# A change to a kernel

A Trainium2 kernel in raw Bass. Each change is traced through the code before it is run; then its result is given, and at the end why.

## The kernel

This version passes the check below. Parts that the changes do not touch are left out, as marked.

~~~python
from collections import namedtuple
from contextlib import ExitStack, contextmanager
import concourse.bass as bass
from concourse import mybir
F32 = mybir.dt.float32
BF16 = mybir.dt.bfloat16
I32 = mybir.dt.int32
ALU = mybir.AluOpType
ACT = mybir.ActivationFunctionType
AX_X = mybir.AxisListType.X
P = 128
D = 128
BATCH, T = 16, 256
N = BATCH * T
NT = N // P
QT = T // P
HEADS = 16
# ... lines 18 to 23 left out
DI, DS, DTR, TAPS = 256, 16, 64, 4
# ... lines 25 to 49 left out
def section(nc, title, *names):
    sems = [nc.alloc_semaphore(f"{title}_{n}") for n in names]
    with ExitStack() as ctx:
        def sb(name, shape, dt=F32):
            return ctx.enter_context(nc.sbuf_tensor(f"{title}_{name}", shape, dt))
# ... lines 55 to 59 left out
def setup(nc, g, t, x_in):
    with section(nc, "setup", "filled", "consts") as s, nc.Block() as block:
        @block.sync
        def _(sp):
# ... lines 64 to 68 left out
        def _(pool):
            for b, v in ((g.ident, 0.0), (g.ident_b, 0.0), (g.neg_b, 0.0), (g.ones_b, 1.0), (g.before, 0.0),
                         (g.ones_row, 1.0), (g.zeros, 0.0)):
                nc.gpsimd.memset(b[:], v).then_inc(s.filled, 1)
            nc.gpsimd.memset(g.blank[:], 0.0).then_inc(s.filled, 1)
            nc.gpsimd.memset(g.xn_row[:, :, D:ROW], 0.0).then_inc(s.filled, 1)
            pool.wait_ge(s.filled, 9)
# ... lines 76 to 87 left out
def normalise(nc, g, title, src, dst, dst_t, scale_col=None, bias_col=None, pool_job=None,
# ... lines 89 to 93 left out
    with section(nc, title, "cols_in", "stats_done", "aggr_done", "var_ready", "std_ready", "rstd_step", "xn_ready",
                 "turned", "t_ready", "job_done", "router_in", "router_scaled", "zeroed", "logits_done", "row_in", "r2_step",
                 "r2_sqrt", "xr_ready", "centre_set", "centred", "w_ready", *ROUTE, *MIX) as s:
        W = s.sb("router", [P, max(n_exp, 1)])
# ... lines 98 to 101 left out
        std = s.sb("std", [P, NT])
        rstd = g.rstd
        inv = s.sb("inv", [P, NT])
# ... lines 105 to 113 left out
        job = beside(s, s.sb) if beside else None
# ... lines 115 to 117 left out
        with nc.Block() as block:
            @block.sync
            def _(sp):
# ... lines 121 to 125 left out
                if router is not None:
                    sp.dma_start(W[:], router).then_inc(s.router_in, 16)
# ... lines 128 to 154 left out
            def _(pool):
# ... lines 156 to 160 left out
            def _(dve):
# ... lines 162 to 183 left out
                if router_scale is not None:
                    dve.wait_ge(s.router_in, 32)
                    nc.vector.tensor_scalar(W[:], W[:], wc[:, 0:1], None, ALU.mult).then_inc(s.router_scaled, 1)
# ... lines 187 to 203 left out
            def _(pe):
# ... lines 205 to 249 left out
            def _(act):
                def roots():
                    act.wait_ge(s.var_ready, 1)
                    nc.scalar.activation(std[:], rstd[:], ACT.Sqrt).then_inc(s.std_ready, 1)
# ... lines 254 to 264 left out
                for b in range(NT // G):
                    if raw and b == 2:
                        act.wait_ge(s.centred, 1)
                        nc.scalar.copy(W[:], g.ps[:, LB - 1, 0:n_exp]).then_inc(s.w_ready, 1)
# ... lines 269 to 291 left out
def second_root(nc, dve, step, root, var, std, inv, r2):
# ... lines 293 to 299 left out
    c.step(v.tensor_tensor(r2[:], var[:], inv[:], ALU.mult))
def second_factor(nc, g, dve, step, root, var, std, inv, r2):
    second_variance(nc, g, dve, step, var)
    second_root(nc, dve, step, root, var, std, inv, r2)
def mamba_front(nc, g, t, u, gate_d, delta, bc_d, r, disp, ybuf, scattered, f):
    SHIFTS = ((1, 0), (0, -1), (2, 1), (3, 2))
    AT_COUNT, AT_SIGMOID = 3, 3
    CH = 512
    NCH = N // CH
    W = 2 * DS
    FROM, BESIDE = 6, 5
    GROUP, LAG = 8, 8
    with section(nc, "front", *ROUTE, "xz_ready", "gate_ready", "gate_out0", "gate_out1", "act_done", "biased",
# ... lines 313 to 319 left out
        w_bc = s.sb("w_bc", [P, W])
        w_dt = s.sb("w_dt", [P, DI])
        b_dt = s.sb("b_dt", [P, DC])
        dtx = s.sb("dtx", [P, 2, CH])
        bc = s.sb("bc", [W, 2, CH])
        with ExitStack() as early:
            job = routing(nc, g, s, lambda name, shape, dt=F32: early.enter_context(
                nc.sbuf_tensor(f"route0_{name}", shape, dt)), t, "route0", E0, 2, CAP0, FIRST_MLP0, r, banks=(4, 5),
                scale=r.r2[:])
# ... lines 329 to 338 left out
        def cols(ch):
            return slice(ch * CH, (ch + 1) * CH)
        with nc.Block() as block:
            @block.sync
            def _(sp):
# ... lines 344 to 360 left out
                for ch in range(BESIDE, NCH):
                    store_rows(ch)
                for p in range(2):
                    sp.wait_ge(gate_out[p], BATCH // 2 * 16)
                    sp.wait_ge(bc_out[p], NCH // 2 * 16)
                sp.wait_ge(s.rows_set, 32)
            @block.gpsimd
            def _(pool):
# ... lines 369 to 387 left out
            def _(pe):
                def chunk(ch):
# ... lines 390 to 398 left out
                    nc.tensor.matmul(g.ps[0:W, bc_bank(ch), :], w_bc[:], x, start=True,
# ... lines 400 to 438 left out
            def _(act):
# ... lines 440 to 473 left out
                for ch in range(3, NCH):
# ... lines 475 to 480 left out
                logarithm(NCH - 1)
            @block.vector
            def _(dve):
                def take(ch):
# ... lines 485 to 489 left out
                    nc.vector.tensor_copy(bc[:, ch % 2], g.ps[0:W, bc_bank(ch), :]).then_inc(s.bc_done, 1)
# ... lines 491 to 531 left out
                for ch in range(2, NCH - 1):
# ... lines 533 to 535 left out
                finish(NCH - 1)
def mamba_scan(nc, g, t, u, gate_d, delta, bc_d, disp, ybuf, r, scattered, f):
# ... lines 538 to 543 left out
    RING, HELD, AHEAD, HELD_X = 3, 4, 3, 4
# ... lines 545 to 551 left out
    NGRP = NT // GRP
# ... lines 553 to 558 left out
    with section(nc, "scan", *names, "skip_made", "zeroed", "du_ready", "bu_made",
# ... lines 560 to 568 left out
        hc = s.sb("hc", [P, RING, DC, TT])
# ... lines 570 to 579 left out
        rows_in, stored = s.sems[:NGRP], (s.stored0, s.stored1)
# ... lines 581 to 600 left out
        with nc.Block() as block:
            @block.sync
            def _(sp):
# ... lines 604 to 626 left out
                def load_tokens(e):
                    if e >= HELD_X:
                        sp.wait_ge(stored[e % 2], ((e - HELD_X) // 2 + 1) * CT * 16)
# ... lines 630 to 644 left out
                for q in range(NQ):
# ... lines 646 to 658 left out
                    if q == Q_LOAD:
                        for p in range(2):
                            sp.wait_ge(stored[p], NE // 2 * CT * 16)
# ... lines 662 to 669 left out
            def _(pool):
# ... lines 671 to 674 left out
                def give_back(e, i):
# ... lines 676 to 678 left out
                    pool.indirect_dma_start(ybuf, bass.IndirectOffsetOnAxis(ap=place, axis=0), eyo[:, e % 2, i, :], None,
                                            bounds_check=ybuf.shape[0] - 1, oob_is_err=False).then_inc(stored[e % 2], 16)
# ... lines 681 to 706 left out
            def _(pe):
# ... lines 708 to 714 left out
                def sum_states(q, c):
                    if c == 0:
                        pe.wait_ge(s.hc_ready, q + 1)
                    nc.tensor.matmul(g.ps[:, Y0 + c, :], g.ident[:], hc[:, q % RING, c], start=False,
# ... lines 719 to 808 left out
            def _(act):
# ... lines 810 to 874 left out
            def _(dve):
# ... lines 876 to 882 left out
                def product(q):
                    dve.wait_ge(s.scan_done, q + 1)
                    dve.wait_ge(c_in[q % HELD], (q // HELD + 1) * 16)
                    if q >= RING:
                        dve.wait_ge(s.sum_done, (q - RING + 1) * DC)
                    v.tensor_tensor(hc[:, q % RING], decays(q), c_rows[:, q % HELD, None, :].to_broadcast([P, DC, TT]),
# ... lines 889 to 895 left out
                def take_result(e):
                    dve.wait_ge(s.y_ready, e + 1)
                    if e >= 2:
                        dve.wait_ge(stored[e % 2], e // 2 * CT * 16)
# ... lines 900 to 913 left out
def scatter(nc, pool, done, src, disp, r, top, tiles=range(NT)):
    for i in tiles:
        for k in range(top):
            pool.indirect_dma_start(disp, bass.IndirectOffsetOnAxis(ap=r.scat_i[:, k, i:i + 1], axis=0),
                                    src[:, i, :], None, bounds_check=disp.shape[0] - 1,
# ... lines 919 to 923 left out
def scatter_choice(nc, pool, done, disp, g, r, n):
    k, i = divmod(n, NT)
    pool.indirect_dma_start(disp, bass.IndirectOffsetOnAxis(ap=r.scat_i[:, k, i:i + 1], axis=0), g.xn_row[:, i, :], None,
                            bounds_check=disp.shape[0] - 1, oob_is_err=False).then_inc(done, 16)
def routing(nc, g, s, sb, t, title, n_exp, top, cap, first, r, banks=(1, 2), scale=None):
    E, K = n_exp, top
    LB, (POS, TOT) = 7, banks
    biased = title in ("route0", "route1")
    bias = r.bias if title == "route0" else sb("bias", [P, E])
# ... lines 933 to 963 left out
    def sync(sp):
        if title == "route1":
            sp.dma_start(bias[:], t["f1_gate_b"].to_broadcast([P, E])).then_inc(s.r_in, 16)
    def tensor(pe):
        pe.wait_ge(s.r_chosen, 1)
        ch = chosen[:].rearrange("p t e -> p (t e)")
        nc.tensor.matmul(g.ps[:, POS, 0:NT * E], g.before[:], ch, start=True, stop=True)
        nc.tensor.matmul(g.ps[:, TOT, 0:NT * E], g.ones_b[:], ch, start=True, stop=True).then_inc(s.r_pos, 1)
    def scalar(act):
        act.wait_ge(s.r_shift, 1)
        if title == "route0":
            nc.scalar.activation(val[:, 0, :], sm[:], ACT.Tanh, scale=0.5)
            nc.scalar.activation(val[:, 1, :], sm[:], ACT.Tanh, scale=-0.5).then_inc(s.r_exp, 1)
        else:
            nc.scalar.activation(p[:], lg[:], ACT.Sigmoid if title == "route1" else ACT.Exp
# ... lines 979 to 983 left out
    def vector_choice(dve):
# ... lines 985 to 987 left out
        if title == "route0":
# ... lines 989 to 1002 left out
        if biased:
            c.step(v.tensor_tensor(p[:] if title == "route0" else lg[:], lps, per_expert(bias[:]), ALU.add))
        if title == "route3":
            c.step(v.tensor_reduce(mx[:], lg[:], AX_X, ALU.max))
            c.step(v.tensor_tensor(lg[:], lg[:], per_token(mx[:]), ALU.subtract))
        if title != "route0":
            dve.sem_inc(s.r_shift, 1)
            dve.wait_ge(s.r_exp, 1)
        if title == "route3":
# ... lines 1012 to 1023 left out
        if title == "route0":
# ... lines 1025 to 1032 left out
    def vector_place(dve):
# ... lines 1034 to 1063 left out
        else:
# ... lines 1065 to 1079 left out
            if title == "route0":
# ... lines 1081 to 1108 left out
    job = Names()
    job.sync, job.tensor, job.scalar, job.vector, job.gpsimd = sync, tensor, scalar, vector, gpsimd
    job.vector_choice, job.vector_place = vector_choice, vector_place
    return job
def route_and_mix(nc, g, s, sb, t, r, k, in_done, m_out, later_loads):
    job = routing(nc, g, s, sb, t, "route1", E1, 2, None, 0, r, scale=g.rstd[:])
# ... lines 1115 to 1127 left out
def grouped(nc, g, s, sb, disp, ybuf, r, w13, w2):
# ... lines 1129 to 1137 left out
    stored = (s.stored0, s.stored1)
# ... lines 1139 to 1144 left out
    def sync(sp):
        for j in range(AHEAD1, NJ):
            sp.wait_ge(stored[j % 2], ((j - AHEAD1) // 2 + 1) * 16)
            load_tokens(sp, j)
# ... lines 1149 to 1213 left out
    def vector(dve):
# ... lines 1215 to 1228 left out
        def give(j):
# ... lines 1230 to 1233 left out
            if j >= 2:
                dve.wait_ge(stored[p], j // 2 * 16)
# ... lines 1236 to 1245 left out
    def gpsimd(pool):
        nc.gpsimd.memset(wc[:, :, :, H1:H1_WIDE], 0.0).then_inc(s.pads_set, 1)
        for j in range(NJ):
            pool.wait_ge(s.y_out, j + 1)
            pool.indirect_dma_start(ybuf, bass.IndirectOffsetOnAxis(ap=xin[:, j % AHEAD1, ID:ID + 1].bitcast(I32), axis=0),
                                    yo[:, j % 2, :], None, bounds_check=2 * N - 1,
                                    oob_is_err=False).then_inc(stored[j % 2], 16)
        for p in range(2):
            pool.wait_ge(stored[p], len(range(p, NJ, 2)) * 16)
    job = Names()
    job.sync, job.tensor, job.scalar, job.vector, job.gpsimd = sync, tensor, scalar, vector, gpsimd
    job.first_tokens = first_tokens
    return job
def layer1(nc, g, t, m_out):
    with ExitStack() as c:
        r = Names()
        r.rows_i = c.enter_context(nc.sbuf_tensor("rows1", [P, 2, NT], I32))
        r.scat_i = c.enter_context(nc.sbuf_tensor("places1", [P, 2, NT], I32))
        r.w = c.enter_context(nc.sbuf_tensor("w1", [P, 2, NT], F32))
        r.tile_e = c.enter_context(nc.sbuf_tensor("tile_e", [1, TILES1], I32))
# ... lines 1266 to 1269 left out
        m = c.enter_context(section(nc, "moe1", "scattered", "weights_in"))
        r.scattered, r.weights_in = m.scattered, m.weights_in
        w13 = c.enter_context(nc.sbuf_tensor("grouped_w13", [P, E1, 2 * H1], F32))
        w2 = c.enter_context(nc.sbuf_tensor("grouped_w2", [P, E1, len(H1_CUTS) * D], F32))
# ... lines 1274 to 1291 left out
def layer3(nc, g, t, out):
    with ExitStack() as c:
        r = Names()
        r.rows_i = c.enter_context(nc.sbuf_tensor("rows3", [P, 1, NT], I32))
        r.scat_i = c.enter_context(nc.sbuf_tensor("places3", [P, 1, NT], I32))
        r.w = c.enter_context(nc.sbuf_tensor("w3", [P, 1, NT], F32))
        disp = nc.dram_tensor("disp3", (E3 * CAP3, ROW), F32, kind="Internal").ap()
        ybuf = nc.dram_tensor("ybuf3", (N, D), F32, kind="Internal").ap()
        r.r2 = c.enter_context(nc.sbuf_tensor("factor3", [P, NT], F32))
        r.row = None
        gated_and_experts(nc, g, t, out, disp, ybuf, r)
def gated_and_experts(nc, g, t, out, disp, ybuf, r):
# ... lines 1304 to 1310 left out
    HELD = 3
    GRP = 4
    NGRP = NT // GRP
# ... lines 1314 to 1316 left out
    with section(nc, "gau", *ROUTE, *names, "w_in", "xs_ready", "turned", "xt_ready",
# ... lines 1318 to 1331 left out
        ex_in, ew_in, stored = (s.ex_in0, s.ex_in1, s.ex_in2), (s.ew_in0, s.ew_in1), (s.stored0, s.stored1)
# ... lines 1333 to 1343 left out
        job = routing(nc, g, s, s.sb, t, "route3", E3, 1, CAP3, 0, r, banks=(H_BANK, TY_BANK), scale=g.rstd[:])
        r2 = r.r2
# ... lines 1346 to 1370 left out
        with nc.Block() as block:
            @block.sync
            def _(sp):
# ... lines 1374 to 1376 left out
                def load_tokens(e):
                    if e >= HELD:
                        for p in range(2):
                            sp.wait_ge(stored[p], landed(p, e - HELD + 1))
# ... lines 1381 to 1390 left out
                for p in range(2):
                    sp.wait_ge(stored[p], landed(p, E3))
# ... lines 1393 to 1404 left out
            def _(pool):
# ... lines 1406 to 1411 left out
                for i in range(NT):
                    pool.indirect_dma_start(disp, bass.IndirectOffsetOnAxis(ap=r.scat_i[:, 0, i:i + 1], axis=0),
                                            g.xn_row[:, i, :], None, bounds_check=disp.shape[0] - 1,
# ... lines 1415 to 1417 left out
                for c in range(NC):
                    lo, n = CUTS[c % 2]
                    pool.wait_ge(s.y_out, c + 1)
                    for i in range(n):
                        place = exin[:, c // 2 % HELD, lo + i, ID:ID + 1].bitcast(I32)
                        pool.indirect_dma_start(ybuf, bass.IndirectOffsetOnAxis(ap=place, axis=0), eyo[:, c % 2, i, :],
                                                None, bounds_check=N - 1, oob_is_err=False).then_inc(stored[c % 2], 16)
            @block.tensor
            def _(pe):
# ... lines 1427 to 1554 left out
            def _(act):
                def scaled_rows(b):
# ... lines 1557 to 1560 left out
                    for i in range(QT):
                        tile = b * QT + i
                        ins = nc.scalar.activation(xs[:, b % 4, i, :], g.xn[:, tile, :], ACT.Copy,
                                                   scale=r2[:, tile:tile + 1])
# ... lines 1565 to 1630 left out
            def _(dve):
# ... lines 1632 to 1683 left out
                def take_result(c):
# ... lines 1685 to 1688 left out
                    if c >= 2:
                        dve.wait_ge(stored[c % 2], landed(c % 2, c // 2))
# ... lines 1691 to 1716 left out
                        add(b)
                    take_result(c - 1)
                    for n in combined_at(step):
                        combine(n)
                for n in range(NGRP):
                    if combine_step(n) >= STEPS:
# ... lines 1723 to 1748 stand in the diff
        for ch in range(NCH - PB, NCH):
            chunk_stored(eng, ch)
    def tensor(pe, beside):
        def product(ch, m):
            if not 0 <= ch < NCH:
                return
            if ch >= BANKS:
                pe.wait_ge((s.p_low_q, s.p_low_k)[m], ch - BANKS + 1)
            nc.tensor.matmul(bank(ch, m), w[:, m, :], g.xn_t[:, ch * CH:(ch + 1) * CH], start=True,
                             stop=True).then_inc((s.p_yq, s.p_yk)[m], 1)
        def subtract_high(ch):
            if not 0 <= ch < NCH:
                return
            for m, high, left in ((0, s.p_high_q, s.p_rem_q), (1, s.p_high_k, s.p_rem_k)):
                pe.wait_ge(high, ch + 1)
                nc.tensor.matmul(bank(ch, m), g.neg_b[:], parts[:, ch % PB, HIGH[m]], start=False,
                                 stop=True, skip_group_check=True).then_inc(left, 1)
        def subtract_mid(ch):
            if not 0 <= ch < NCH:
                return
            for m, mid, left in ((0, s.p_mid_q, s.p_last_q), (1, s.p_mid_k, s.p_last_k)):
                pe.wait_ge(mid, ch + 1)
                nc.tensor.matmul(bank(ch, m), g.neg_b[:], parts[:, ch % PB, MID[m]], start=False,
                                 stop=True, skip_group_check=True).then_inc(left, 1)
        pe.wait_ge(s.p_w_in, 64)
        for ch in range(NCH + 2):
# ... lines 1775 to 1778 left out
            if ch >= NCH - 1:
                beside(ch - NCH + 1)
        pe.wait_ge(s.p_low_q, NCH)
        pe.wait_ge(s.p_low_k, NCH)
    def vector(dve, beside):
        def take(ch, ready, part, done):
            if not 0 <= ch < NCH:
                return
            dve.wait_ge(ready, ch + 1)
            if part is HIGH and ch >= PB:
                dve.wait_ge(stored[ch % PB], ch // PB * 32)
            nc.vector.tensor_scalar(parts[:, ch % PB, part[0]], bank(ch, 0), b[:, 0:1], None, ALU.add).then_inc(done, 1)
        dve.wait_ge(s.p_w_in, 64)
        for ch in range(NCH + 2):
            take(ch, s.p_yq, HIGH, s.p_high_q)
            take(ch - 2, s.p_last_q, LOW, s.p_low_q)
            take(ch - 1, s.p_rem_q, MID, s.p_mid_q)
            if ch >= NCH - 1:
                beside(ch - NCH + 1)
    def scalar(act):
        def take(ch, ready, part, done):
            if not 0 <= ch < NCH:
                return
            act.wait_ge(ready, ch + 1)
            if part is HIGH and ch >= PB:
                act.wait_ge(stored[ch % PB], ch // PB * 32)
            nc.scalar.activation(parts[:, ch % PB, part[1]], bank(ch, 1), ACT.Identity, bias=b[:, 1:2]).then_inc(done, 1)
        act.wait_ge(s.p_w_in, 64)
        for ch in range(NCH + 2):
            take(ch - 2, s.p_last_k, LOW, s.p_low_k)
# ... lines 1809 to 1815 stand in the diff
              ybuf=None, r=None, dense=None):
    PAIRS = HEADS // 2
    NP = BATCH * PAIRS
    NG = HEADS // 4
    LEAD = 12
    RING = 4
    BUFS = 4
    KR, KM = 48, 50
    HR = P // 2
    W = 3 * P if causal else 2 * T
# ... lines 1826 to 1829 left out
    FILLS = BUFS + 3
    MID = (6 if moe else 4) * PAIRS
    GRP = 4
    NGRP = NT // GRP
    FIRST_GRP = MID // PAIRS // 2
    NCH = N // 512
# ... lines 1836 to 1840 left out
    if dense:
        names += ["fc_in", "fw_in0", "fw_in1", "f_r2", "f_sqrt", "f_xs", "f_turned", "f_x2", "f_att", "f_xa", "f_up", "f_act",
                  "f_y", "f_yt", "f_z", "f_zb", "f_zg", "f_added"]
    with section(nc, title, *names, *PROJECT, "w_in", "filled", "ones_set", "consts", "biased", "qk_in0", "qk_in1", "qk_in2", "qk_in3",
# ... lines 1845 to 1851 left out
        qs = s.sb("qs", [P, BUFS, PAIRS, T], BF16)
        ks = s.sb("ks", [P, BUFS, PAIRS, T], BF16)
        vx = s.sb("vx", [P, 2, QT, HEADS, P // 4])
        mb = s.sb("mb", [P, 2, PAIRS, 2 * (3 if causal else 2)])
# ... lines 1856 to 1860 left out
        mx_in = (s.mx_in0, s.mx_in1)
        gathered = s.sems[:NGRP]
        p_w = s.sb("p_w", [P, 2, D])
        p_b = s.sb("p_b", [P, 2])
        def weights(sp):
            for i in range(2):
                sp.dma_start(p_w[:, i, :], project[2 * i]).then_inc(s.p_w_in, 16)
                sp.dma_start(p_b[:, i:i + 1], project[2 * i + 1]).then_inc(s.p_w_in, 16)
            for dst, src in ((bo_s, bo), (wv_s, wv), (wo_s, wo), (bv_s, bv)):
                sp.dma_start(dst[:], src).then_inc(s.w_in, 16)
        def load_half(sp, b, half):
            tok, p, at = slice(b * T, (b + 1) * T), b % BUFS, half * HR
            for row, n in ((0, 3), (3, 2), (5, 1)):
                sp.dma_start(qs[at + row * HD:at + (row + n) * HD, p], q_parts[
# ... lines 1875 to 1883 stand in the diff
            nc.gpsimd.memset(mb[:], 0.0).then_inc(s.filled, 1)
            for p in range(2):
                nc.gpsimd.memset(vx[:, p], 0.0).then_inc(s.filled, 1)
            n_consts = 0
            if causal:
                for c in (half_eye, ahead_k, ahead_q):
                    nc.gpsimd.memset(c[:], 0.0).then_inc(s.consts, 1)
# ... lines 1891 to 1897 left out
                        nc.gpsimd.affine_select(out=k, in_=k, compare_op=ALU.is_ge, fill=-1e30, base=h * HR,
                                                pattern=[[-1, P]], channel_multiplier=1).then_inc(s.consts, 1)
                        nc.gpsimd.affine_select(out=q, in_=q, compare_op=ALU.is_ge, fill=-1e30, base=-h * HR,
                                                pattern=[[1, P]], channel_multiplier=-1).then_inc(s.consts, 1)
                        n_consts += 3
                pool.wait_ge(s.consts, n_consts)
            pool.wait_ge(s.filled, FILLS)
# ... lines 1905 to 1921 stand in the diff
            job = moe(s, s.sb)
        if dense:
            job = dense(s, s.sb)
        def m_slot(i):
            return 3 if i < BESIDE else (2 * (i - LEAD) + 1) % 3
        def s_slot(i):
            return 2 * i % 3
        steps = range(-LEAD, NP + PAIRS)
        def top(eng, b):
            eng.wait_ge(s.mt_ready, b + 1)
            for half in range(2):
                eng.dma_start(qs[half * HR + KR:half * HR + KM, b % BUFS],
                              mt[half * 2 * PAIRS:(half + 1) * 2 * PAIRS, b % 2, :]).then_inc(mx_in[b % 2], 16)
        with nc.Block() as block:
            @block.sync
            def _(sp):
                def load(b):
                    if b % 2 == 0:
# ... lines 1940 to 1951 stand in the diff
                        job.first_tokens(sp)
                    if b + BUFS < BATCH:
                        sp.wait_ge(s.s_ready, (b + 1) * PAIRS)
                        load(b + BUFS)
                    if (moe or dense) and (b + 1) * PAIRS == MID:
                        job.sync(sp)
            @block.gpsimd
            def _(pool):
# ... lines 1960 to 1980 left out
                        if j < FIRST_GRP:
                            pool.wait_ge(s.out_done, 2 * j + h + 1)
                        nc.gpsimd.tensor_tensor(g.x[:, tiles, :], g.x[:, tiles, :], result_rows[0][:, tiles, :],
                                                ALU.add).then_inc(s.combined, 1)
                if dense:
                    pool.wait_ge(s.w_in, 64)
                    pool.wait_ge(s.p_low_q, NCH)
                    for i in range(0, NT, 2):
                        nc.gpsimd.tensor_tensor(g.x[:, i:i + 2, :], g.x[:, i:i + 2, :],
                                                bo_s[:, None, :].to_broadcast([P, 2, D]), ALU.add).then_inc(s.biased, 2)
                    job.gpsimd(pool)
                if moe:
                    for n in range(2 * NT):
                        i, (k, tile) = n // 2, divmod(n, NT)
                        if n % 2 == 0:
                            if 1 <= i < NCH:
                                pool.wait_ge(s.p_low_q, i)
                            elif NCH <= i < NCH + LEAD // 3:
                                pool.wait_ge(s.m_taken, 3 * (i - NCH + 1))
                            elif i >= NCH + LEAD // 3:
                                pool.wait_ge(s.p_ready, 2 * (i - NCH - LEAD // 3) + 1)
                        if tile == 0:
                            mark(k)
                        if n == 2 * NCH:
                            pool.wait_ge(s.w_in, 64)
                        pool.indirect_dma_start(disp, bass.IndirectOffsetOnAxis(ap=r.scat_i[:, k, tile:tile + 1], axis=0),
                                                g.xn_row[:, tile, :], None, bounds_check=disp.shape[0] - 1,
                                                oob_is_err=False).then_inc(r.scattered, 16)
                        if 2 * NCH <= n < 2 * NCH + NT:
                            add_bias(n - 2 * NCH)
# ... lines 2011 to 2021 left out
            def _(pe):
                def maximum(i):
                    b, j = divmod(i, PAIRS)
# ... lines 2025 to 2048 left out
                def scores(i):
                    b, j = divmod(i, PAIRS)
                    p = b % BUFS
                    if j == 0:
                        pe.wait_ge(mx_in[b % 2], (b // 2 + 1) * 32)
# ... lines 2054 to 2073 left out
                def values(gi, k):
                    b, jg = divmod(gi, NG)
# ... lines 2076 to 2082 left out
                    for r in range(4):
                        i, half = 2 * gi + r // 2, r % 2
                        ins = nc.tensor.matmul(g.ps[r * 32:(r + 1) * 32, O_BANK, q0:T],
                                               vx[:, b % 2, k, 4 * jg + r, :],
                                               pr[:, i % RING, half, k * T:k * T + T - q0],
# ... lines 2088 to 2090 left out
                def turn_outputs(b, q):
                    pe.wait_ge(s.o_taken, (b + 1) * NG)
# ... lines 2093 to 2098 left out
                    for gi in range(NG):
                        ins = nc.tensor.transpose(g.ps[:, MISC, gi * P:(gi + 1) * P],
                                                  ot[:, b % 2, gi, q * P:(q + 1) * P], g.ident[:])
                    ins.then_inc(s.ot_turned, 1)
                def turn_back(b):
                    pe.wait_ge(s.n_done, 2 * b + 2)
                    for q in range(QT):
                        ins = nc.tensor.transpose(g.ps[:, MISC, q * P:(q + 1) * P], on[:, q, :], g.ident[:])
                    ins.then_inc(s.back_turned, 1)
                def turn_maximum(b):
# ... lines 2109 to 2113 left out
                    for q in range(QT):
                        ins = nc.tensor.matmul(g.ps[0:4 * PAIRS, MISC, q * P:(q + 1) * P],
                                               m2[:, q].rearrange("p g a j -> p (g a j)"), g.ident_b[:],
# ... lines 2117 to 2125 left out
                def project_out(b):
                    pe.wait_ge(s.back_done, b + 1)
                    pe.wait_ge(s.vx_ready, min(b + 3, BATCH))
                    for q in range(QT):
                        ins = nc.tensor.matmul(g.ps[:, MISC, q * D:(q + 1) * D], on_t[:, q * P:(q + 1) * P], wo_s[:],
# ... lines 2131 to 2134 left out
                parts.tensor(pe, maximum)
                for step in steps:
                    b, j = divmod(step, PAIRS)
                    if (moe or dense) and step == MID:
# ... lines 2139 to 2141 left out
                        pe.wait_ge(s.out_done, MID // PAIRS - 1)
# ... lines 2143 to 2145 left out
                    if step + LEAD == PAIRS:
# ... lines 2147 to 2162 left out
            def _(act):
                if dense:
                    job.root(act)
                parts.scalar(act)
                nc.scalar.preload_act_table(ACT.Exp)
                def exponent(i):
                    act.wait_ge(s.s_ready, i + 1)
                    if i >= RING:
                        act.wait_ge(s.pv_done, i // 2 - 1)
                    at = 2 * s_slot(i)
                    nc.scalar.activation(pr[:, i % RING], g.ps[:, at:at + 2, 0:W], ACT.Exp,
                                         scale=scale).then_inc(s.p_ready, 1)
                def take_outputs(gi):
                    act.wait_ge(s.pv_done, gi + 1)
                    nc.scalar.copy(ot[:, gi // NG % 2, gi % NG, :], g.ps[:, O_BANK, 0:T]).then_inc(s.o_taken, 1)
                for step in steps:
                    b, j = divmod(step, PAIRS)
                    if 4 <= step <= NP + 2 and step % 2 == 0:
                        take_outputs(step // 2 - 2)
# ... lines 2182 to 2187 stand in the diff
                        act.wait_ge(s.back_turned, b)
                        nc.scalar.copy(on_t[:], g.ps[:, MISC, 0:T]).then_inc(s.back_done, 1)
                    if 0 <= b + 1 < BATCH and j == TURN:
                        act.wait_ge(s.turned_nm, b + 2)
                        if b >= 1:
                            act.wait_ge(mx_in[(b + 1) % 2], (b - 1) // 2 * 32 + 32)
# ... lines 2194 to 2200 stand in the diff
                if dense:
                    job.variance(dve)
                dve.wait_ge(s.w_in, 64)
                def reduce(i):
                    b, j = divmod(i, PAIRS)
                    dve.wait_ge(s.m_ready, i + 1)
                    at = 2 * m_slot(i)
                    if causal:
                        v.tensor_reduce(mb[:, b % 2, j, :].rearrange("p (g n) -> p g n", g=2),
                                        g.ps[:, at:at + 2, 0:W].rearrange("p g (n k) -> p g n k", k=P),
# ... lines 2211 to 2215 left out
                def split_maximum(b):
                    c = Chain(dve, s.m_step, b * (3 if causal else 1))
                    dve.wait_ge(s.m_taken, (b + 1) * PAIRS)
# ... lines 2219 to 2225 left out
                    c.step(v.tensor_copy(m2[:, :, :, 0, :], found.rearrange("p j g n -> p n g j")))
                    v.tensor_tensor(m2[:, :, :, 1, :], found.rearrange("p j g n -> p n g j"), m2[:, :, :, 0, :],
                                    ALU.subtract).then_inc(s.nm_ready, 1)
                def normal(b, q):
# ... lines 2230 to 2233 left out
                    v.reciprocal(rc[:, q, :], o[:, :, HD]).then_inc(s.r_step, 1)
                    dve.wait_ge(s.r_step, 2 * b + q + 1)
                    v.tensor_tensor(on[:, q, :].rearrange("p (h d) -> p h d", d=HD), o[:, :, 0:HD],
                                    rc[:, q, :, None].to_broadcast([P, HEADS, HD]), ALU.mult).then_inc(s.n_done, 1)
                parts.vector(dve, reduce)
                for step in steps:
                    b, j = divmod(step, PAIRS)
                    if dense and step == 0:
                        job.factor(dve)
                    if (moe or dense) and step == MID:
                        dve.wait_ge(s.out_done, MID // PAIRS - 1)
                        job.vector(dve)
                    if BESIDE <= step + LEAD < NP:
                        reduce(step + LEAD)
                        if (step + LEAD) % PAIRS == PAIRS - 1:
                            split_maximum((step + LEAD) // PAIRS)
                    if b >= 1 and j in (OT0, OT1):
                        normal(b - 1, j - OT0)
                    if 0 <= b + 1 < BATCH and j == VALUES:
                        dve.wait_ge(s.v_ready, b + 2)
                        v.tensor_tensor(vx[:, (b + 1) % 2, :, :, 0:HD],
                                        g.ps[:, MISC, 0:QT * D].rearrange("p (k h d) -> p k h d", k=QT, h=HEADS),
                                        bv_s[:, None, :].to_broadcast([P, QT, D]).rearrange(
                                            "p k (h d) -> p k h d", h=HEADS), ALU.add).then_inc(s.vx_ready, 1)
                    if b >= 1 and j == OUT:
# ... lines 2259 to 2262 left out
                        if dense and step >= MID:
# ... lines 2264 to 2317 left out
    job = Names()
    job.products, job.tensor, job.first, job.last = product, tensor, first, last
    return job
def attn2(nc, g, t, m):
    qp = nc.dram_tensor("q2_parts", (3, D, N), BF16, kind="Internal").ap()
    kp = nc.dram_tensor("k2_parts", (3, D, N), BF16, kind="Internal").ap()
    def prologue(loads, fill):
        normalise(nc, g, "norm2", g.x, g.xn, g.xn_t, prefetch=loads, pool_job=lambda pool, rows_done: fill(pool))
    attention(nc, g, "att2", prologue, (m.wq[:], m.bq[:], t["a2_wk"], t["a2_bk"]), m.wv[:], m.bv[:], t["a2_wo"],
              t["a2_bo"].to_broadcast([P, D]), qp, kp, False, HD ** -0.5,
              dense=lambda s, sb: dense_experts(nc, g, s, sb, t))
def dense_experts(nc, g, s, sb, t):
    MB, RUN = 2, N // 2 // E2
    C = MB * RUN
    CT = C // P
    W2, B1, B2, WN = FC * P, 2 * FC * P, 2 * FC * P + FC, 2 * FC * P + FC + 1
    H_BANK, A_BANK, Y_BANK, T_BANK, Z_BANK = 0, 4, 5, 6, 7
    w = sb("fw", [P, 2, WN])
    ht = sb("ht", [P, FC, C])
    aw = sb("aw", [P, D])
    nw = sb("nw", [P, D])
    ab = sb("ab", [P, 1])
    nb = sb("nb", [P, D])
    ln_g = sb("ln_g", [P, 1])
    ln_b = sb("ln_b", [P, 1])
    var = sb("var", [P, NT])
    std = sb("std", [P, NT])
    inv = sb("inv", [P, NT])
    r2 = sb("r2", [P, NT])
    xs = sb("xs", [P, E2, CT, D])
    x2 = sb("x2_t", [P, 2, C])
    xa = sb("xa", [P, 2, C])
    yt = sb("yt", [P, C])
    zb = sb("zb", [P, C])
    z = sb("z", [P, C])
    w_in = (s.fw_in0, s.fw_in1)
    def tiles(e):
        return (2 * e, 2 * e + 1, NT // 2 + 2 * e, NT // 2 + 2 * e + 1)
    def run_of(ap, e):
# ... lines 2357 to 2365 left out
    def sync(sp):
        for e in range(2, E2):
            sp.wait_ge(s.f_yt, e - 1)
            load_weights(sp, e)
    def root(act):
        act.wait_ge(s.f_r2, 3)
        nc.scalar.activation(std[:], var[:], ACT.Sqrt).then_inc(s.f_sqrt, 1)
    def variance(dve):
        second_variance(nc, g, dve, s.f_r2, var)
    def factor(dve):
        second_root(nc, dve, s.f_r2, s.f_sqrt, var, std, inv, r2)
    def gpsimd(pool):
        pool.wait_ge(s.f_r2, 8)
        for e in range(E2):
            for i, tile in enumerate(tiles(e)):
                ins = nc.gpsimd.tensor_scalar(xs[:, e, i, :], g.xn[:, tile, :], r2[:, tile:tile + 1], None, ALU.mult)
# ... lines 2382 to 2513 left out
    job = Names()
    job.weights, job.sync, job.gpsimd, job.tensor, job.scalar, job.vector = weights, sync, gpsimd, tensor, scalar, vector
    job.root, job.variance, job.factor = root, variance, factor
    return job
def layer0(nc, g, t, x_in):
    with ExitStack() as l:
# ... lines 2520 to 2524 left out
        m = l.enter_context(section(nc, "moe0", "scattered", "taps_in", "taps_scaled", "scan_in", "bias_in"))
        u = l.enter_context(nc.sbuf_tensor("u", [P, DC, N], F32))
        delta = l.enter_context(nc.sbuf_tensor("delta", [P, DC, N], F32))
        r = Names()
        r.const_w = l.enter_context(nc.sbuf_tensor("const_w0", [P, 2, NT], F32))
        r.scat_i = l.enter_context(nc.sbuf_tensor("places0", [P, 2, NT], I32))
        r.w = l.enter_context(nc.sbuf_tensor("w0", [P, 2, NT], F32))
        r.r2 = l.enter_context(nc.sbuf_tensor("factor0", [P, NT], F32))
        r.row = t["f0_norm"].to_broadcast([P, D])
        r.bias = l.enter_context(nc.sbuf_tensor("router_bias0", [P, E0], F32))
# ... lines 2535 to 2537 left out
        f.a_neg = l.enter_context(nc.sbuf_tensor("a_neg", [P, DC, DS], F32))
        f.d_col = l.enter_context(nc.sbuf_tensor("d_col", [P, DC], F32))
        f.near_last = l.enter_context(nc.sbuf_tensor("near_last", [P, NT - ADDED_IN_FRONT, D], F32))
        f.w_out = l.enter_context(nc.sbuf_tensor("w_out_m", [P, DC, D], F32))
        with ExitStack() as c:
            f.bc = c.enter_context(nc.sbuf_tensor("b_conv", [P, DC], F32))
            f.w = c.enter_context(nc.sbuf_tensor("w_in_sb", [P, 2 * DI], F32))
            f.wk = c.enter_context(nc.sbuf_tensor("w_taps", [P, TAPS, DI], F32))
# ... lines 2546 to 2560 left out
def program(nc, t, out):
    with ExitStack() as ctx:
        def sb(name, shape, dt=F32):
            return ctx.enter_context(nc.sbuf_tensor(name, shape, dt))
        g = Names()
        g.ps = ctx.enter_context(nc.psum_tensor("banks", [P, 8, 512], F32))
# ... lines 2567 to 2574 left out
        g.before = sb("before", [P, P], BF16)
# ... lines 2576 to 2582 left out
        with section(nc, "load", "x_in0", "x_in1", "x_in2", "x_in3") as s:
# ... lines 2584 to 2588 left out
def layouts(i):
# ... lines 2590 to 2607 left out
    def pack(w1, b1, w2, b2):
        w1, b1, w2, b2 = (np.asarray(a) for a in (w1, b1, w2, b2))
        e, _, f = w1.shape
# ... lines 2611 to 2627 left out
    by_d = np.arange(D).reshape(HEADS // 2, 2, HD).transpose(2, 1, 0).ravel()
# ... lines 2629 to 2639 left out
    for m, order in (("q", by_d), ("v", np.arange(D))):
        a, b = np.asarray(i["L2_attn_a_" + m]), np.asarray(i["L2_attn_b_" + m])
        rank = a.shape[1]
        big_a = np.zeros((HEADS, rank, HEADS, HD), a.dtype)
        big_b = np.zeros((HEADS, rank, HEADS, HD), b.dtype)
        for h in range(HEADS):
# ... lines 2646 to 2666 left out
def kernel(**inputs):
# ... lines 2668 to 2672 left out
    t = {name: nc.dram_tensor(name, a.shape, mybir.dt.from_np(a.dtype), kind="ExternalInput").ap()
# ... lines 2674 to 2678 left out
~~~

## The check

Each version is built for the chip and then run in the instruction-level simulator with its race detector on. The run must end, and the outputs must be finite and agree with the reference within bounds. A version can fail by a data race, a semaphore race, a deadlock, NaN or inf, wrong values, a read of memory that it has not written, or a refusal by the build. The simulator fills memory that was never written with NaN and refuses most reads of bytes that still belong to an earlier tile. The race detector takes semaphore waits and drains, with what follows from them, as order. Queue order serves between TensorE's matmuls and transposes, except in the row-tile case below; on another engine it does not order a compute instruction's write after an earlier compute instruction's read, whatever the distance. It also counts as data races, when nothing orders them, two engines on one PSUM bank and 32-partition quadrant, reads included; two matmuls from different row tiles of one tiling mode into one bank and quadrant; and two Pool instructions in which different Q7 cores both read or both write the same 16 partitions, the cores being counted from each operand's start partition. A wait on an engine's compute instruction covers its earlier compute instructions. Most reads of SBUF or PSUM bytes last written under another tensor's name are refused, padding included.

## Change 1, to the kernel above

~~~diff
--- before.py
+++ after.py
@@ -1723,26 +1723,21 @@
                         combine(n)
 PROJECT = ("p_w_in", "p_yq", "p_yk", "p_high_q", "p_high_k", "p_rem_q", "p_rem_k", "p_mid_q", "p_mid_k", "p_last_q",
            "p_last_k", "p_low_q", "p_low_k", "p_stored0", "p_stored1", "p_stored2",
-           "p_stored3")
-def projections(nc, g, s, sb, w, b, q_parts, k_parts, early_load):
+           "p_stored3", "p_stored4", "p_stored5", "p_stored6")
+def projections(nc, g, s, sb, w, b, q_parts, k_parts):
     CH = 512
     NCH = N // CH
-    EARLY, PB, BANKS = 1, 4, 3
+    PB, BANKS = 7, 3
     parts = sb("p_parts", [P, PB, 6, CH], BF16)
-    stored = (s.p_stored0, s.p_stored1, s.p_stored2, s.p_stored3)
+    stored = (s.p_stored0, s.p_stored1, s.p_stored2, s.p_stored3, s.p_stored4, s.p_stored5, s.p_stored6)
     HIGH, MID, LOW = (0, 5), (1, 4), (2, 3)
     def bank(ch, m):
         return g.ps[:, 2 * (ch % BANKS) + m, :]
-    def sync(sp):
-        for ch in range(NCH):
-            for m, out, low in ((0, q_parts, s.p_low_q), (1, k_parts, s.p_low_k)):
-                sp.wait_ge(low, ch + 1)
-                sp.dma_start(out[:, :, ch * CH:(ch + 1) * CH].rearrange("a r t -> r a t"),
-                             parts[:, ch % PB, 3 * m:3 * m + 3]).then_inc(stored[ch % PB], 16)
-            if ch == EARLY:
-                sp.wait_ge(stored[0], 32)
-            if EARLY <= ch < EARLY + 4:
-                early_load(sp, (ch - EARLY) // 2, (ch - EARLY) % 2)
+    def store(sp, ch):
+        for m, out, low in ((0, q_parts, s.p_low_q), (1, k_parts, s.p_low_k)):
+            sp.wait_ge(low, ch + 1)
+            sp.dma_start(out[:, :, ch * CH:(ch + 1) * CH].rearrange("a r t -> r a t"),
+                         parts[:, ch % PB, 3 * m:3 * m + 3]).then_inc(stored[ch % PB], 16)
     def chunk_stored(eng, ch):
         eng.wait_ge(stored[ch % PB], (ch // PB + 1) * 32)
     def all_stored(eng):
@@ -1809,7 +1804,7 @@
             take(ch, s.p_yk, HIGH, s.p_high_k)
             take(ch - 1, s.p_rem_k, MID, s.p_mid_k)
     job = Names()
-    job.sync, job.tensor, job.vector, job.scalar = sync, tensor, vector, scalar
+    job.store, job.tensor, job.vector, job.scalar = store, tensor, vector, scalar
     job.chunk_stored, job.all_stored = chunk_stored, all_stored
     return job
 def attention(nc, g, title, prologue, project, wv, bv, wo, bo, q_parts, k_parts, causal, scale, moe=None, disp=None,
@@ -1875,9 +1870,6 @@
                     0:n, :, tok].rearrange("a (d g j) t -> g (a d) j t", g=2, j=PAIRS)[half]).then_inc(qk_in[p], 16)
                 sp.dma_start(ks[at + row * HD:at + (row + n) * HD, p], k_parts[
                     3 - n:3, :, tok].rearrange("a (d g j) t -> g (a d) j t", g=2, j=PAIRS)[half]).then_inc(qk_in[p], 16)
-        def early_load(sp, b, half):
-            sp.wait_ge(s.filled, FILLS)
-            load_half(sp, b, half)
         def fill(pool):
             for p in range(BUFS):
                 nc.gpsimd.memset(ks[:, p], -1.0).then_inc(s.filled, 1)
@@ -1905,17 +1897,17 @@
             nc.gpsimd.memset(vx[:, :, :, :, HD:HD + 1], 1.0).then_inc(s.ones_set, 1)
             pool.wait_ge(s.ones_set, 1)
         prologue(weights, fill)
+        pr = s.sb("pr", [P, RING, 2, W])
+        ot = s.sb("ot", [P, 2, NG, T])
+        rc = s.sb("rc", [P, 2, HEADS])
+        on = s.sb("on", [P, QT, D])
+        on_t = s.sb("on_t", [P, T])
         m = s.sb("m", [P, PAIRS, 2, QT])
         m2 = s.sb("m2", [P, QT, 2, 2, PAIRS], BF16)
         mt = s.sb("mt", [4 * PAIRS, 2, T], BF16)
         with ExitStack() as early:
             parts = projections(nc, g, s, lambda name, shape, dt=F32: early.enter_context(
-                nc.sbuf_tensor(f"{title}_{name}", shape, dt)), p_w, p_b, q_parts, k_parts, early_load)
-        pr = s.sb("pr", [P, RING, 2, W])
-        ot = s.sb("ot", [P, 2, NG, T])
-        rc = s.sb("rc", [P, 2, HEADS])
-        on = s.sb("on", [P, QT, D])
-        on_t = s.sb("on_t", [P, T])
+                nc.sbuf_tensor(f"{title}_{name}", shape, dt)), p_w, p_b, q_parts, k_parts)
         if moe:
             gb = s.sb("gb", [P, NT, D])
             result_rows = (g.xn, gb)
@@ -1940,12 +1932,19 @@
                         parts.chunk_stored(sp, b // 2)
                     for half in range(2):
                         load_half(sp, b, half)
-                parts.sync(sp)
+                sp.wait_ge(s.filled, FILLS)
+                parts.store(sp, 0)
+                load(0)
+                load(1)
+                for ch in range(1, 4):
+                    parts.store(sp, ch)
                 load(2)
+                sp.wait_ge(mx_in[0], 32)
+                for ch in range(4, NCH):
+                    parts.store(sp, ch)
+                load(3)
                 for b in range(BATCH - 1):
                     top(sp, b + 1)
-                    if b == 0:
-                        load(3)
                     if b == 2 and dense:
                         job.weights(sp)
                     if moe and (b + 1) * PAIRS == MID:
@@ -2182,6 +2181,8 @@
                     if (moe or dense) and step == MID:
                         job.scalar(act)
                         nc.scalar.preload_act_table(ACT.Exp)
+                    if step == PAIRS:
+                        parts.all_stored(act)
                     if 0 <= step < NP:
                         exponent(step)
                     if b >= 1 and j == BACK:
@@ -2194,7 +2195,6 @@
                         nc.scalar.copy(mt[:, (b + 1) % 2, :], g.ps[0:4 * PAIRS, MISC, 0:T]).then_inc(s.mt_ready, 1)
                         if b == -1:
                             top(act, 0)
-                            parts.all_stored(act)
             @block.vector
             def _(dve):
                 v = nc.vector
~~~

### Trace

1. The hunks, in order.
   - `PROJECT` gains `p_stored4` to `p_stored6`. `projections` loses `early_load`, `PB` goes 4 to 7, and `p_parts` becomes `[P, 7, 6, 512]` BF16. `sync` becomes `store(sp, ch)`.
   - `job.store` replaces `job.sync`.
   - `early_load` leaves `attention`, with its `sp.wait_ge(s.filled, FILLS)`.
   - `pr`, `ot`, `rc`, `on`, `on_t` are allocated before `p_parts`, no longer after its release.
   - The sync queue now interleaves stores 0..7, loads 0..3 and `sp.wait_ge(mx_in[0], 32)`; `load(3)` comes before `top(sp, 1)`.
   - On ScalarE, `parts.all_stored(act)` is added at `step == PAIRS`.
   - It is removed after `top(act, 0)`.

2. Slots and semaphores. NCH = 4096/512 = 8. Chunks 0..6 take slots 0..6, and chunk 7 takes slot 0. For ch = 7 both takers wait `stored[0]` at 7//7*32 = 32, which is chunk 0's two DMAs of 16. `chunk_stored(7)` waits (1+1)*32 = 64. The tail loop, NCH-PB = 1 to 7, covers slots 1..6 and 0. Can chunk 7's increments meet a wait for 32? Its q store follows `load(0)`, where the sync queue itself passed 32. The counts close.

3. Can the sync queue deadlock on `mx_in[0]`? Those 32 come from `top(act, 0)` at b = -1, after `parts.scalar`. The scalar takers reach chunk 7 needing only chunk 0 stored, and store 0 precedes the wait. Maxima for b = 0 need `load(0)`. Steps start at -12, so maxima up to i = 11 (b = 1) are made by step -1 and need `load(1)`. Both loads precede the wait. `load(2)` serves i = 16 at step 4, also before it. `load(3)` serves i = 24 at step 12. `all_stored(act)` at step 8 needs stores 4..7, which follow the wait and need only `p_low_q` and `p_low_k`. No cycle appears.

4. The `filled` wait removed with `early_load` is replaced by `sp.wait_ge(s.filled, FILLS)` ahead of store 0, so all loads into `qs` and `ks` still follow the fills. Loads 0 and 1 depend on chunk 0 (two batches of 256 tokens). `load(0)` waits for it and `load(1)` follows on the same queue.

5. Which tensors share bytes with `p_parts` now? It lives in `with ExitStack() as early`, so its bytes are free for what is allocated next. Before, its size was 4*6*512*2 = 24576 bytes. In attention 2, `W = 2 * T` = 512, so `pr` is 4*2*512*4 = 16384 and `ot` is 2*4*256*4 = 8192, together exactly 24576. Only `pr` and `ot` lay over it there, and `all_stored(act)` stood ahead of ScalarE's writes to both. Now `p_parts` is 7*6144 = 43008 bytes, and the next allocations are `gb` and the moe job's tensors in attention 1, or `dense_experts`' tensors in attention 2.

6. Attention 1. `gb` is 32*128*4 = 16384 bytes over slots 0..2. The printed job uses on TensorE, ScalarE and VectorE begin at step MID = 6*8 = 48, after `all_stored(act)` at step 8. The scatter loop on Pool also waits `p_ready` up to 2*(31-12)+1 = 39, that is, past exponent 38 on ScalarE. Some Pool lines are left out; nothing printed touches these bytes earlier.

7. Attention 2: where do the dense tensors fall? tiles(e) lists four tiles, so CT = 4, C = 512, RUN = 256 and E2 = 8. FC is not printed; the banks H_BANK = 0 and A_BANK = 4 leave four hidden banks, which fits FC = 4. Bytes from the start of the freed region:
   - `fw`: 2*1029*4 = 8232.
   - `ht`: 4*512*4 = 8192, to 16424.
   - `aw`, `nw`, `ab`, `nb`, `ln_g`, `ln_b`: 512+512+4+512+4+4 = 1548, to 17972.
   - `var` 17972..18100, `std` to 18228, `inv` to 18356, `r2` to 18484.
   - `xs`: 16384, to 34868.
   
   Slot 2 of `p_parts` is 12288..18432, and its sixth row starts at 12288+5*1024 = 17408. So `var`, `std` and `inv` lie in `parts[:, 2, 5]`, the high k part of chunk 2. Padding of small tensors shifts this little. A smaller FC moves them to earlier bytes; FC = 2 gives 4120+4096+1548 = 9764, slot 1. Still inside 43008. The dense total, with `x2_t`, `xa`, `yt`, `zb` and `z`, is about 49204, above 43008, so this section's peak space does not grow.

8. Are `var` and `std` written before the projections and used after? VectorE runs `if dense: job.variance(dve)` ahead of `parts.vector(dve, reduce)`. ScalarE runs `job.root(act)` ahead of `parts.scalar(act)`, with `nc.scalar.activation(std[:], var[:], ACT.Sqrt)`. Then the projections write all seven slots. With FC = 4, ScalarE's `take(2, s.p_yk, HIGH, s.p_high_k)` writes `parts[:, 2, 5]` through `nc.scalar.activation(parts[:, ch % PB, part[1]], ...)`. Those are 512 bf16 values over bytes 17408..18432, hence over all of `var` and `std`.

9. Does a later line write them again? At `if dense and step == 0: job.factor(dve)`, VectorE calls `second_root(nc, dve, s.f_r2, s.f_sqrt, var, std, inv, r2)`. Its first lines are left out. Its printed last line is `v.tensor_tensor(r2[:], var[:], inv[:], ALU.mult)`, which reads `var`. `second_variance` is not called again in this path. So `var` is read after all projection chunks have been taken, when its bytes were last written as `p_parts`. The read is of another tensor's data, on every schedule: VectorE's own queue puts `parts.vector` before step 0, and LOW of every chunk there needs the chain of TensorE passes.

10. Is the overwrite itself a race? In its ch = 2 iteration ScalarE first waits `p_last_k` ≥ 1, which follows `p_high_k` ≥ 1, which follows the root activation. So the write over `var` and `std` is ordered after the root's accesses. No race is raised there; the damage shows at the later read.

11. Other conflicts in attention 2. `factor` writes `inv` and `r2` at step 0, and Pool writes `xs` (slots 3 to 5) once `f_r2` reaches 8. The stores out of those slots are DMAs that `all_stored(act)` covers only at step 8. Pool's printed waits are `w_in`, `p_low_q` and `f_r2`, none of them on `p_stored`. That is a possible data race, since the Trainium skill's DMA page gives only the completion semaphore as proof that a transfer has finished. For `xs` it follows `factor`; for `inv` it needs chunk 2's k store still unfinished at step 0.

12. Weighing. The slot counts, the sync order and attention 1 hold on the printed lines. In attention 2 the enlarged `p_parts` covers `var` and `std`, which are filled before the projections and consumed after them. That read is certain whatever the schedule. The races on `inv` and `xs` depend on unfinished stores and come at or after the same routine. The forecast is a refused read of bytes last written under `p_parts`, with a data race as the runner-up.

Verdict before the run: it reads memory that it has not written, or goes out of bounds (chance of passing: 5 in 100).

### Result

The version failed with a data race.

~~~text
RaceCondition: Single-core race (core 0)
WRITE(att2_inv) without proper synchronization with prior op READ(att2_p_parts) that updates att2_p_stored2 to 32, but this WRITE only waited on att2_p_stored2 >= 0 since its last clear or decrement (56 increments before that are not counted). The prior op is SDMA packets on HWDGE queue of SP (qSPDynamicHW) engines 0,1,2,3,4,5,6,7,8,9,10,11,12,13,14,15 (#721 on engine 0).
Prior Instruction I-18568 :  SP DMACopy wait:S[att2_p_low_k]>=3 out=[dt.bfloat16@k2_parts_set+1024:[[4096, 128], [524288, 3], [1, 512]]] in=[dt.bfloat16@att2_p_parts_set+7680:[[21504, 128], [512, 3], [1, 512]]] queue=qSPDynamicHW mode=Copy oob_is_err=True cce_op=AluOpType.bypass single_packet=False ant_dge_precooked=True  update:S[att2_p_stored2]+=16
Current Instruction I-22514 : DVE Reciprocal wait:S[att2_f_sqrt]>=1 out=[dt.float32@att2_inv_set:[[32, 128], [1, 32]]] in=[dt.float32@att2_std_set:[[32, 128], [1, 32]]]  update:S[att2_f_r2]++1
~~~

## Trying a fix

Step 11 named this race: `att2_inv`, written by I-22514, lies under `p_parts` slot 2, read by I-18568, whose `att2_p_stored2` count of 32 DVE never awaits. Repair: place the four factor tensors beyond 43008 bytes, also curing step 9's `var`; Pool awaits all stores before `xs`.

~~~diff
--- before.py
+++ after.py
@@ -1988,4 +1988,5 @@
                         nc.gpsimd.tensor_tensor(g.x[:, i:i + 2, :], g.x[:, i:i + 2, :],
                                                 bo_s[:, None, :].to_broadcast([P, 2, D]), ALU.add).then_inc(s.biased, 2)
+                    parts.all_stored(pool)
                     job.gpsimd(pool)
                 if moe:
@@ -2341,8 +2342,4 @@
     ln_g = sb("ln_g", [P, 1])
     ln_b = sb("ln_b", [P, 1])
-    var = sb("var", [P, NT])
-    std = sb("std", [P, NT])
-    inv = sb("inv", [P, NT])
-    r2 = sb("r2", [P, NT])
     xs = sb("xs", [P, E2, CT, D])
     x2 = sb("x2_t", [P, 2, C])
@@ -2351,4 +2348,8 @@
     zb = sb("zb", [P, C])
     z = sb("z", [P, C])
+    var = sb("var", [P, NT])
+    std = sb("std", [P, NT])
+    inv = sb("inv", [P, NT])
+    r2 = sb("r2", [P, NT])
     w_in = (s.fw_in0, s.fw_in1)
     def tiles(e):
~~~

With FC = 4, `var` to `r2` start near byte 48692, past 43008, so the projections neither overwrite them nor race with them. `xs` still overlies slots, but Pool now awaits every store; those stores need no Pool work after that wait, so no cycle appears. The total space is unchanged. The other dense tensors are written, on the printed lines, after ScalarE's `all_stored`. Left-out lines remain the main risk. Chance of passing: 84 in 100.

The patched version passed the check.

The run confirms that the patched version passes; it was not run on a chip. The patch cures the fault and keeps the seven slots and the new store order. It gives up any overlap of Pool's `xs` work with unfinished stores. The move of the four tensors and the Pool wait were not run separately. FC = 4 is not printed, though the reported overlap bears it out; when the left-out dense bodies first write is likewise inferred, from their printed call places.

## Why change 1 failed

The deciding rule is the check's: waits and drains make order, and a compute instruction's write over freed bytes must be ordered by them, directly or through other waits, after the store that reads those bytes. In the first kernel only `pr` and `ot` lay over `p_parts` in attention 2, both behind `all_stored(act)`. A chip would be exposed too: the Trainium skill's DMA page makes the completion semaphore the proof, and the clobbered `std` gives wrong factors whatever the timing (not run).

The trace in hindsight. Step 12 went wrong, resting on step 11. Step 11 found the exact pair, `inv` against chunk 2's k store, but said it "needs chunk 2's k store still unfinished at step 0". The detector judges by waits, not by whether the store happens to be finished. No printed VectorE wait before step 0 covers `p_stored2`, so the missing order was enough.

Step 12 then put the read of `var` first. The call `second_root(nc, dve, s.f_r2, s.f_sqrt, var, std, inv, r2)` and its printed last line `v.tensor_tensor(r2[:], var[:], inv[:], ALU.mult)` show that `inv` must be written before that read of `var`. The reported Reciprocal also reads `std`, which step 8 had shown overwritten. Why the race was reported ahead of that read the message does not say.

Steps 7 and 8 hold on recount: the overwriting of `var` and `std` is real, though no run reported it. The patched version moves both tensors out of those bytes and puts a wait ahead of `xs`.

To carry over. When a scratch buffer grows or its covering tensors move, lay out what is next allocated over its freed bytes, and require for each compute instruction's write there an order, by waits or drains or what follows from them, after the buffer's accesses to the same bytes. A tensor that is filled before the buffer is used and read after it needs other bytes. Count a missing order as a race under such a detector, however late the write comes.
